# A change to a kernel

A Trainium2 kernel in raw Bass. Each change is traced through the code before it is run; then its result is given, and at the end why.

## The inputs

The reference program's inputs, by name, type and shape:

~~~text
x: float32 [16, 512, 256]
adj: int32 [16, 512, 512]
L0_gnn_Wq: float32 [256, 256]
L0_gnn_Wk: float32 [256, 256]
L0_gnn_Wv: float32 [256, 256]
L0_gnn_Wg: float32 [256, 512]
L0_gnn_bg: float32 [256]
L0_ffn_router_w: float32 [256, 8]
L0_ffn_Wg: float32 [8, 256, 512]
L0_ffn_Wu: float32 [8, 256, 512]
L0_ffn_Wd: float32 [8, 512, 256]
L0_ffn_Sg: float32 [256, 512]
L0_ffn_Su: float32 [256, 512]
L0_ffn_Sd: float32 [512, 256]
~~~

## The kernel

This version passes the check below. Parts that the changes do not touch are left out, as marked.

~~~python
from collections import namedtuple
from contextlib import ExitStack
import concourse.bass as bass
from concourse import mybir
P = 128
F32 = mybir.dt.float32
F32R = mybir.dt.float32r
BF16 = mybir.dt.bfloat16
I32 = mybir.dt.int32
U32 = mybir.dt.uint32
U16 = mybir.dt.uint16
ALU = mybir.AluOpType
ACT = mybir.ActivationFunctionType
AX_X = mybir.AxisListType.X
LN_EPS = 1e-5
MASKED = -1e30
BLOCK = 512
XW = 256 + 8
UNIT_AT = {"L0": 0, "M0": 1, "Q1": 2, "K1": 4, "V0": 6, "V1": 8, "C0": 10, "C1": 11, "R0": 12, "Z0": 14, "Z1": 15, "Z2": 16,
           "Z3": 17, "P0": 18, "P1": 19, "Q0": 22, "K0": 24, "X0": 29, "X1": 30}
HALVES = "QKV"
ACT_AT = {"exp": 5}
TURNED_BY_VECTOR = (14, 22)
DVE_AT = {"choose": 3, "mark": 4, "weigh": 6, "place": 14, "stat": 12, "var": 12, "bias0": 4, "bias1": 16, "gate": (17, 19),
          "x1": (18, 20), "stat2": (19, 21), "var2": 23}
POOL_AT = {"diff": 8, "x1": 10, "rstd": 12, "xn": 13, "rstd2": 24, "xn2": 25}
SCATTER_AT = {16 + j: j for j in range(8)}
SEAM_BANKS = {"L0": 5, "M0": 5, "C0": 4, "C1": 5, "R0": 4, "Z0": 5, "Z1": 4, "Z2": 5, "Z3": 4, "X0": 5, "X1": 4}
LAST_BANKS = {"L0": 5, "M0": 4, "R0": 5}
SEAM_HEAD = 4
SEAM_BEHIND = {"M0": "L0", "C1": "M0", "R0": "C0", "Z0": "C1", "Z1": "R0", "Z2": "Z0", "Z3": "Z1", "X0": "Z2", "X1": "Z3"}
LAST_BEHIND = {"L0": "X0", "M0": "X1", "R0": "L0"}
SEAM_RANKS = 14
SHARED_ORDER = (1, 0, 2)
SHARED_HIGH = {11: 1, 15: 0, 17: 2}
SHARED_LOW = {12: (1, 0), 13: (1, 1), 16: (0, 0), 17: (0, 1), 22: (2, 0), 24: (2, 1)}
FIRST_HIGH, FIRST_LOW = 24, 26
COUNT, SPLIT, TABLES, HALF_TABLES = 7, 8, 9, 10
Attention = namedtuple("Attention", "sync tensor scalar vector pool unit RT s_done t_free t_full pv s_rt g_full g_free "
                                    "s_st s_ref s_xnst")
Experts = namedtuple("Experts", "sync tensor scalar vector pool count")
def seam(nb, slots, count, slot, step, prepare=None):
    for b in range(-1, nb):
        for p in range(slots):
            slot(b, p)
            if prepare is not None and b == nb - 1:
                prepare(p)
    for p in range(SEAM_HEAD):
        slot(nb, p)
    groups = [[(nb, p), (nb, p + 1)] for p in range(SEAM_HEAD, slots, 2)] + [[(nb + 1, 0)]]
    groups += [[(nb + 1, p), (nb + 1, p + 1)] for p in range(1, slots - 1, 2)]
    for n in range(count):
        for q in range(4):
            step(n, q)
            if 4 * n + q < len(groups):
                for b, p in groups[4 * n + q]:
                    slot(b, p)
def attention_phase(nc, sems, held, banks, x, adj, wqkv, wgate, bg, router_w, xn_dram, x1_dram, xt2_dram, xg_dram,
                    ident, msum, xn2, xs, idx, s_scat, region):
    NB, N, D = x.shape
    NT = N // P
    NH = 8
    DK = D // NH
    KF = D // P
    HPT = P // DK
    SCALE = float(DK) ** -0.5
    E = router_w.shape[1]
    TURN = 3
    EXP = 1
    EVAC = 4
    PV = 12
    BACK = 21
    RING = 8
    GRP = 4
    TB_ = 2 * GRP
    HALF = 2 * P
    POS = NH * NT
    if True:
        def sb(name, shape, dt=F32):
            return held.enter_context(nc.sbuf_tensor(name, shape, dt))
        def sem(name):
            return sems.enter_context(nc.semaphore(name))
        S = banks[0:2]
        T = banks[2:4]
        C = banks[4]
        G = banks[5:8]
        QH, QL, KH, KL = range(4)
        SR = 3 * DK
        qk = sb("qk", [P, KF, 4, N], F32R)
        wqkv_h = sb("wqkv_h", [P, KF, 3 * D], F32R)
        wqkv_l = sb("wqkv_l", [P, KF, 3 * D], F32R)
        xn = sb("xn", [P, NT, D])
        adj_i = sb("adj_i", [P, 2, N], I32)
        xt_h0, xt_l0 = (sb(name, [P, KF, N], F32R) for name in ("xt_h0", "xt_l0"))
# ... lines 95 to 194 left out
        RT_MAX = NT
        RT_IX = RT_MAX + NT
        RT_EF = RT_IX + 1
        RT_OH = RT_EF + 1
        RT_MB = RT_OH + 1
        RT_DL = RT_MB + 1
        RT_MSD = RT_DL + 1
        RT_EA = RT_MSD + 1
        RT_W0 = RT_EA + 1
        RT_W1 = RT_W0 + 3
        RT_MS = RT_W1 + 1
        RT_PICK = RT_MS + 1
        RT_SLOT = RT_PICK + 1
        RT_IDX = RT_SLOT + 1
        RT = RT_IDX
# ... lines 210 to 213 left out
        UNITS = {p: name for name, p in sorted(UNIT_AT.items(), key=lambda x: x[1])}
        ORDER = list(UNITS.values())
        NU = len(ORDER)
        HI = [u for u in ORDER if u[0] in "PQKC"]
        EARLY = [u for u in ORDER if UNIT_AT[u] < UNIT_AT["C0"]]
        PIECES = {p: [] for p in range(POS)}
        END_AT = {}
        for u in ORDER:
            n_pieces = 2 if u[0] in HALVES else 1
            for piece in range(n_pieces):
                PIECES[UNIT_AT[u] + piece].append((u, piece, piece == n_pieces - 1))
            END_AT[u] = UNIT_AT[u] + n_pieces - 1
        DONE = {p: [u for u in ORDER if END_AT[u] == p] for p in range(POS)}
        def has(b, name, att, pre, post):
            kind = name[0]
            return (late(b) if kind in "RLM" else att if kind == "V" or name in ("Q1", "K1") else
                    post if kind in "CZX" else pre)
        def late(b):
            return b >= 2 if isinstance(b, int) else True
        def unit(b, name):
            return (b + 1) * NU + ORDER.index(name)
        def bank(b, name):
            if b >= NB:
                return banks[(SEAM_BANKS if b == NB else LAST_BANKS)[name]]
            return G[unit(b, name) % 3]
        def hi_index(b, name):
            return (b + 1) * len(HI) + HI.index(name)
        def flags(b):
            return (b + 1) % 2, 0 <= b < NB, b < NB - 1, 1 <= b <= NB
        def behind(b, p, lag, att):
            if p >= lag:
                return b, p - lag, att
            before = att if not isinstance(b, int) else 0 < b <= NB
            return b - 1, p - lag + POS, before
        def copied(n, by_vector):
            whole, rest = n // POS, n % POS
            v = whole * len(TURNED_BY_VECTOR) + sum(p < rest for p in TURNED_BY_VECTOR)
            return v if by_vector else n - v
        def tile_of(p):
            return p // 16, p // 8 % 2, p % GRP, 2 * (p // 8 % 2) + p % 8 // GRP
        def pieces(b, p):
            if b == 0:
                return [u for u in PIECES[p] if u[0] not in EARLY]
            if b == NB and p == UNIT_AT["R0"]:
                return [u for u in PIECES[p] if u[0] != "R0"]
            if b == NB and p == SEAM_RANKS:
                return [("R0", 0, True)] + PIECES[p]
            return PIECES[p]
        def done(b, p):
            return [u for u in DONE.get(p, []) if b != 0 or u not in EARLY]
        def first(b):
            return isinstance(b, int) and b == -1
        def send_head(eng, r, part=range(3)):
            m, j = r // HPT, r % HPT
            for rows in part:
                a, c = [(QH, KH), (QL, KH), (QH, KL)][rows]
                eng.dma_start(f32(stack[DK * rows:DK * rows + DK, r, :, :]),
                              f32(qk[DK * j:DK * j + DK, m, a:c + 1:c - a, :])).then_inc(s_ref[r], 16)
        def sync(sp):
# ... lines 273 to 280 left out
            def refs(batch, unit_done, heads):
                for r in heads:
                    sp.wait_ge(g_free, unit_done)
                    send_head(sp, r)
            def begin(b):
                par, att, pre, post = flags(b)
                B = b + 1
                A = b - 1
# ... lines 289 to 311 left out
                if att:
                    sp.wait_ge(s_full, b * POS)
                    sp.nop().then_inc(s_held_sp, 1)
                    refs(b, unit(b, "K1") + 1, range(GRP, NH))
            def end(b):
                par, att, pre, post = flags(b)
                B = b + 1
                A = b - 1
# ... lines 320 to 354 left out
        def tensor(pe):
            pe.wait_ge(s_const, 9)
            def split(out, lh, ll, rh, rl, first, last):
                pe.matmul(out, lh, rh, start=first, stop=False)
                pe.matmul(out, lh, rl, start=False, stop=False)
                return pe.matmul(out, ll, rh, start=False, stop=last)
            def turn(out, src, kf):
                for i in range(NT):
                    last = pe.transpose(out[:, P * i:P * i + P], src[:, i, P * kf:P * kf + P], ident[:, :])
                return last
            def do_unit(b, par, name, piece, end):
                B, A = b + 1, b - 1
# ... lines 367 to 369 left out
                if piece == 0 and not (isinstance(b, int) and b == -1 and ORDER.index(name) < 2):
                    if b == NB + 1 and name != "R0":
                        pe.wait_ge(g_free, unit(NB, LAST_BEHIND[name]) + 1)
                    elif b == NB + 1:
                        pe.wait_ge(g_free, unit(b, LAST_BEHIND[name]) + 1)
                    elif b == NB and name in SEAM_BEHIND:
                        pe.wait_ge(g_free, unit(b, SEAM_BEHIND[name]) + 1)
                    elif b < NB:
                        pe.wait_ge(g_free, unit(b, name) - 2)
                    elif name == "L0":
                        pe.wait_ge(g_free, unit(b, name) - 1)
                if name[0] == "P":
# ... lines 382 to 423 left out
                elif name[0] == "M":
                    pe.wait_ge(g_free, unit(b, "L0") + 1)
                    last = pe.transpose(o[:, 0:P], lgt[:, :], ident[:, :])
                elif name[0] == "R":
# ... lines 428 to 437 left out
            def at(b, p):
# ... lines 439 to 476 left out
                if was and ep % TB_ == 0:
                    g, r = ep // 16, ep // TB_ % 2
                    if ep == 0:
                        pe.wait_ge(g_free, unit(eb, "V1") + 1)
                    if r == 0 and not (isinstance(eb, int) and eb == 0 and g == 0):
                        pe.wait_ge(s_norm, eb * 2 + g)
                    pe.wait_ge(t_free, copied(eb * POS + ep + TB_, False))
                    if any(ep <= q < ep + TB_ for q in TURNED_BY_VECTOR):
                        pe.wait_ge(t_freev, copied(eb * POS + ep + TB_, True))
                    for kt in range(NT):
                        for j in range(GRP):
                            last = pe.matmul(C[DK * j:DK * j + DK, HALF * r:HALF * r + HALF],
                                             v[:, kt, GRP * g + j, :], pt[r][:, j, kt, :],
                                             start=kt == 0, stop=kt == NT - 1)
                    last.then_inc(pv, 1)
                eb, ep, was = behind(b, p, BACK + 1, att)
                if was and ep % 16 == 0:
                    g = ep // 16
                    pe.wait_ge(s_ct, eb * 2 + g + 1)
                    for i in range(NT):
                        last = pe.transpose(C[:, P * i:P * i + P], ct[g][:, P * i:P * i + P], ident[:, :])
                    last.then_inc(b_full, 1)
            return at
        def scalar(act):
            zf = z[:, :, :].rearrange("p i d -> p (i d)")
            df = diff[:, :, :].rearrange("p i d -> p (i d)")
            def evacuate(b, par, name):
                B, A = b + 1, b - 1
                o = bank(b, name)
                k = int(name[1])
                act.wait_ge(g_full, unit(b, name) + 1)
                if name[0] in "ZLM":
                    act.wait_ge(g_free, unit(b, name))
                if name[0] == "P":
                    act.activation(xt_h[par][:, k, :], o[:, :], ACT.Copy).then_inc(g_hi, 1)
                elif name[0] in "QK":
                    if name[0] == "Q":
                        for h in range(GRP * k, GRP * k + GRP):
                            act.wait_ge(s_ref[h], (B - k) * 48)
                    act.activation(qk[:, k, QH if name[0] == "Q" else KH, :], o[:, :], ACT.Copy).then_inc(g_hi, 1)
                elif name[0] == "Z":
                    act.wait_ge(s_st, A * 32)
                    act.activation(z[:, k, :], o[:, 0:D], ACT.Tanh, scale=0.5).then_inc(g_free, 1)
                elif name[0] == "C":
                    act.activation(ct_h[:, k, :], o[:, :], ACT.Copy).then_inc(g_hi, 1)
                elif name[0] == "L":
                    act.wait_ge(g_full, unit(b - 1, "M0") + 1)
                    act.activation(lgt[:, :], o[:, 0:P], ACT.Copy).then_inc(g_free, 1)
                elif name[0] == "M":
                    act.wait_ge(s_rt, (b - 2) * RT)
                    act.activation(lg[:, :, :], o[:, 0:P].rearrange("p (i c) -> p i c", c=DK)[:, :, 0:E],
                                   ACT.Copy).then_inc(g_free, 1)
            def pass_by(b, name):
                act.wait_ge(g_full, unit(b, name) + 1)
                if name in HI:
                    act.wait_ge(g_hi, hi_index(b, name))
                else:
                    act.wait_ge(g_free, unit(b, name))
                act.nop().then_inc(g_hi if name in HI else g_free, 1)
            def second_choice(A):
                act.wait_ge(s_rt, A * RT + RT_DL)
                act.activation(el[:, :], dl[:, :], ACT.Exp).then_inc(s_el, 1)
            def at(b, p):
                par, att, pre, post = flags(b)
                A = b - 1
                if first(b) and p == UNIT_AT["P0"] + 1:
                    act.wait_ge(s_w, 80)
                    act.activation(wqkv_h[:, 0, :], zf[:, 0:3 * D], ACT.Copy).then_inc(s_set, 1)
                    act.activation(wqkv_h[:, 1, :], df[:, 0:3 * D], ACT.Copy).then_inc(s_set, 1)
                if first(b) and p == UNIT_AT["P1"] + 2:
                    act.activation(wg_h[:, :, :], x1[:, :, :], ACT.Copy).then_inc(s_set, 1)
                for name in ["L0"] if b > NB and p == 0 else [] if b > NB and p == 1 else done(b, p - 1):
                    if name[0] in "RVX":
                        pass
                    elif has(b, name, att, pre, post):
                        evacuate(b, par, name)
                    else:
                        pass_by(b, name)
                eb, ep, was = behind(b, p, EVAC, att)
                if was and ep not in TURNED_BY_VECTOR:
                    n = eb * POS + ep
                    act.wait_ge(t_full, n + 1)
                    if ep % TB_ == 0 and (not isinstance(eb, int) or eb > 0 or ep >= 16):
                        act.wait_ge(pv, eb * 4 + ep // TB_ - 1)
                    g, r, j, tq = tile_of(ep)
                    act.activation(pt[r][:, j, :, P * (tq % 2):P * (tq % 2) + P],
                                   T[ep % 2][:, :].rearrange("p (k q) -> p k q", q=P),
                                   ACT.Copy).then_inc(t_free, 1)
                eb, ep, was = behind(b, p, EXP, att)
                if was:
                    n = eb * POS + ep
                    i = ep % RING
                    g, r, j, tq = tile_of(ep)
                    if ep % 16 == 0 and (not isinstance(eb, int) or eb > 0):
                        act.wait_ge(s_norm, eb * 2 + g - 1)
                    act.wait_ge(s_done, n + 1)
                    act.activation(pf[i][:, :], pf[i][:, :], ACT.Exp, bias=nmax[:, i:i + 1], scale=-1.0,
                                   accum_out=den[:, g, tq, j:j + 1]).then_inc(p_exp, 1)
                eb, ep, was = behind(b, p, BACK, att)
                if was and ep % 16 == 0:
                    g = ep // 16
                    act.wait_ge(pv, eb * 4 + 2 * g + 2)
                    if not (isinstance(eb, int) and eb == 0):
                        act.wait_ge(b_full, eb * 2 + g - 1)
                    act.activation(ct[g][:, :], C[:, :], ACT.Copy).then_inc(s_ct, 1)
                if p == ACT_AT["exp"] and late(b):
                    second_choice(b - 2)
                if first(b) and p == POS - 1:
                    par0, att0, pre0, post0 = flags(0)
                    for name in EARLY:
                        if has(0, name, att0, pre0, post0):
                            if name[0] != "V":
                                evacuate(0, par0, name)
                        else:
                            pass_by(0, name)
            return at
        def vector(dve):
            zf = z[:, :, :].rearrange("p i d -> p (i d)")
            df = diff[:, :, :].rearrange("p i d -> p (i d)")
            dve.memset(f32(pick2[:, :]), 0.0).then_inc(s_pick, 1)
            dve.wait_ge(s_pick, 1)
            dve.memset(f32(pick2[0:2, :]), 1.0).then_inc(s_set, 1)
            dve.memset(rw_wide[:, :, :], 0.0).then_inc(s_pick, 1)
            def split_qkv(k):
                dve.wait_ge(s_set, 2 + k)
                dve.tensor_tensor(wqkv_l[:, k, :], (df if k else zf)[:, 0:3 * D], f32(wqkv_h[:, k, :]),
                                  ALU.subtract).then_inc(s_lo, 1)
            def prepare():
                dve.memset(msum[:, :], 0.0).then_inc(s_rt0, 1)
                dve.wait_ge(s_const, 9)
                dve.tensor_scalar(xs_meta[:, :, 3], tok_i[:, :], -float(N), None, ALU.add).then_inc(s_rt0, 1)
                dve.tensor_copy(iota_e[:, :], iota_i[:, :]).then_inc(s_rt0, 1)
                dve.wait_ge(s_rt0, 3)
                dve.tensor_scalar(start_e[:, :], iota_e[:, :], float(region), None, ALU.mult).then_inc(s_rt0, 1)
                dve.tensor_copy(bgh[:, :], bgt[:, :]).then_inc(s_set, 1)
                dve.wait_ge(s_pick, 2)
# ... lines 613 to 622 left out
            def scores_mask(b, par, k):
                B = b + 1
                dve.wait_ge(s_adj, B * 32 + 16 * k + 16)
                if not isinstance(b, int) or b >= 1:
                    dve.wait_ge(s_done, b * POS)
                dve.tensor_scalar(bias_q[par][:, 2 * k:2 * k + 2, :], adj_i[:, :, :], 0.0, MASKED,
                                  ALU.is_equal, ALU.mult).then_inc(s_bias, 1)
            def first_batch():
                dve.wait_ge(s_x, 16)
                statistics(xn, stats, s_stat, 0, range(NT))
                variance(stats, mv, vr, s_stat, 0)
                dve.wait_ge(s_rstd, 1)
                for i in range(NT):
                    dve.tensor_scalar(xn[:, i, :], xn[:, i, :], mv[:, i, 0:1], rstd[:, i:i + 1],
                                      ALU.subtract, ALU.mult).then_inc(s_xn, 1)
            def low(b, par, name):
                B, A = b + 1, b - 1
                o = bank(b, name)
                k = int(name[1])
                if name[0] in "PQKC":
                    dve.wait_ge(g_hi, hi_index(b, name) + 1)
                else:
                    dve.wait_ge(g_full, unit(b, name) + 1)
                dve.wait_ge(g_free, unit(b, name))
                if name[0] == "P":
                    dve.tensor_tensor(xt_l[par][:, k, :], o[:, :], f32(xt_h[par][:, k, :]), ALU.subtract).then_inc(g_free, 1)
                elif name[0] in "QK":
                    hi, lo = (QH, QL) if name[0] == "Q" else (KH, KL)
                    dve.tensor_tensor(qk[:, k, lo, :], o[:, :], f32(qk[:, k, hi, :]), ALU.subtract).then_inc(g_free, 1)
                elif name[0] == "C":
                    dve.tensor_tensor(ct_l[:, k, :], o[:, :], f32(ct_h[:, k, :]), ALU.subtract).then_inc(g_free, 1)
                elif name[0] == "V":
                    if not isinstance(b, int) or b >= 1:
                        dve.wait_ge(pv, b * 4)
                        dve.nop().then_inc(s_held_dve, 1)
                    dve.tensor_copy(v[:, 2 * k:2 * k + 2, :, :].rearrange("p i h d -> p (i h) d"),
                                    o[:, :].rearrange("p (j d) -> p j d", d=DK)).then_inc(g_free, 1)
                elif name[0] == "X":
                    dve.wait_ge(s_mix, A * 4 + 3)
                    dve.nop().then_inc(s_held_dve, 1)
                    dve.tensor_copy(zf[:, N * k:N * k + N], o[:, :]).then_inc(g_free, 1)
                elif name[0] == "R":
                    dve.tensor_tensor(posb[:, :, :], o[:, 0:NT * E].rearrange("p (i e) -> p i e", e=E),
                                      start_e[:, :].rearrange("p (o e) -> p o e", o=1).to_broadcast([P, NT, E]),
                                      ALU.add).then_inc(g_free, 1)
            def skip(b, name):
                if name in HI:
                    dve.wait_ge(g_hi, hi_index(b, name) + 1)
                else:
                    dve.wait_ge(g_full, unit(b, name) + 1)
                dve.wait_ge(g_free, unit(b, name))
                dve.nop().then_inc(g_free, 1)
            def statistics(src, st, s, base, tiles):
                if 0 in tiles:
                    dve.wait_ge(s, base)
                for i in tiles:
                    dve.bn_stats(st[:, i, :], src[:, i, :]).then_inc(s, 1)
            def variance(st, m, va, s, base):
                dve.wait_ge(s, base + NT)
                dve.nop().then_inc(s_held_dve, 1)
                for i in range(NT):
                    dve.bn_aggr(m[:, i, :], st[:, i, :]).then_inc(s, 1)
                dve.wait_ge(s, base + 2 * NT)
                dve.tensor_scalar(va[:, :], m[:, :, 1], LN_EPS, None, ALU.add).then_inc(s, 1)
            def normalise(b, g):
                dve.wait_ge(b_full, b * 2 + g + 1)
                dve.wait_ge(p_exp, b * POS + 16 * g + 16)
                if g == 0 and (not isinstance(b, int) or b >= 1):
                    dve.wait_ge(s_d, b * 2)
                    dve.nop().then_inc(s_held_dve, 1)
                    dve.wait_ge(g_full, unit(b, "C1") + 1)
                    dve.nop().then_inc(s_held_dve, 1)
                dve.reciprocal(rden[:, g, :, :], den[:, g, :, :]).then_inc(s_den, 1)
                dve.wait_ge(s_den, b * 2 + g + 1)
                dve.tensor_tensor(c_tok[:, :, P * g:P * g + P].rearrange("p i (j d) -> p i j d", d=DK),
                                  C[:, :].rearrange("p (i j d) -> p i j d", j=GRP, d=DK),
                                  rden[:, g, :, :].rearrange("p i (j o) -> p i j o", o=1)
                                  .to_broadcast([P, NT, GRP, DK]), ALU.mult).then_inc(s_norm, 1)
            def choose(A):
                rt = A * RT
                dve.wait_ge(g_free, unit(A + 2, "M0") + 1)
                dve.wait_ge(s_rt, rt)
                dve.nop().then_inc(s_held_dve, 1)
# ... lines 706 to 712 left out
                dve.tensor_copy(ef[:, :, :], ix8[:, :, 0:2]).then_inc(s_rt, 1)
            def mark(A):
                rt = A * RT
                dve.wait_ge(s_rt, rt + RT_EF)
                oh = onehot[:, :, :]
                dve.tensor_tensor(oh, ef[:, :, :].rearrange("p i (k o) -> p (i k) o", o=1)
                                  .to_broadcast([P, 2 * NT, E]),
                                  iota_e[:, :].rearrange("p (o e) -> p o e", o=1)
                                  .to_broadcast([P, 2 * NT, E]), ALU.is_equal).then_inc(s_rt, 1)
                dve.wait_ge(s_rt, rt + RT_OH)
                ohk = oh.rearrange("p (i k) e -> p i k e", k=2)
                dve.tensor_tensor(mb[:, :, :], ohk[:, :, 0, :], ohk[:, :, 1, :], ALU.add).then_inc(s_rt, 1)
                dve.tensor_tensor(dl[:, :], mx8[:, :, 1], mx8[:, :, 0], ALU.subtract).then_inc(s_rt, 1)
                dve.wait_ge(s_rt, rt + RT_MB)
                dve.tensor_reduce(msd[:, :], mb[:, :, :].rearrange("p i e -> p e i"), AX_X,
                                  ALU.add).then_inc(s_rt, 1)
            def weigh(A):
                rt = A * RT
                wv = xs_meta[:, :, 0:2]
                dve.wait_ge(s_el, A + 1)
                dve.wait_ge(s_scat, A * 16 * 2 * NT)
                dve.tensor_scalar(ea[:, :], el[:, :], 1.0, None, ALU.add).then_inc(s_rt, 1)
                dve.wait_ge(s_rt, rt + RT_EA)
                dve.reciprocal(wv[:, :, 0], ea[:, :]).then_inc(s_rt, 1)
                dve.wait_ge(s_rt, rt + RT_W0)
                dve.tensor_copy(xs_meta[:, :, 2], ef[:, :, 0]).then_inc(s_rt, 1)
                dve.tensor_scalar(xs_meta[:, :, 3], xs_meta[:, :, 3], float(N), None, ALU.add).then_inc(s_rt, 1)
                dve.tensor_tensor(wv[:, :, 1], el[:, :], wv[:, :, 0], ALU.mult).then_inc(s_rt, 1)
            def place(b, par):
                rt = (b - 2) * RT
                dve.wait_ge(g_full, unit(b, "R0") + 1)
                low(b, par, "R0")
                dve.tensor_tensor(msum[:, :], msum[:, :], msd[:, :], ALU.add).then_inc(s_rt, 1)
                dve.wait_ge(g_free, unit(b, "R0") + 1)
                oh = onehot[:, :, :].rearrange("p (i k) e -> p i k e", k=2)
                dve.tensor_tensor(pick[:, :, :, :], oh, posb[:, :, :].rearrange("p i (o e) -> p i o e", o=1)
                                  .to_broadcast([P, NT, 2, E]), ALU.mult).then_inc(s_rt, 1)
                dve.wait_ge(s_rt, rt + RT_PICK)
                sv = slot[:, :]
                dve.tensor_reduce(sv, pick[:, :, :, :].rearrange("p i k e -> p (i k) e"), AX_X,
                                  ALU.add).then_inc(s_rt, 1)
                dve.wait_ge(s_rt, rt + RT_SLOT)
                dve.tensor_copy(idx[:, :, :].rearrange("p i k -> p (i k)"), sv).then_inc(s_rt, 1)
            def at(b, p):
                par, att, pre, post = flags(b)
                B, A = b + 1, b - 1
                if att:
                    n = b * POS + p
                    r = p % RING
                    tq = tile_of(p)[3]
                    if p - EVAC in TURNED_BY_VECTOR:
                        ep = p - EVAC
                        dve.wait_ge(t_full, b * POS + ep + 1)
                        if b > 0 or ep >= 16:
                            dve.wait_ge(pv, b * 4 + ep // TB_ - 1)
                        gv, rv, jv, tv = tile_of(ep)
                        dve.tensor_copy(pt[rv][:, jv, :, P * (tv % 2):P * (tv % 2) + P],
                                        T[ep % 2][:, :].rearrange("p (k q) -> p k q", q=P)).then_inc(t_freev, 1)
                    dve.wait_ge(s_full, n + 1)
                    if p == 0:
                        dve.wait_ge(s_bias, b * 2 + 2)
                    if not isinstance(b, int) or b > 0 or p >= RING:
                        dve.wait_ge(t_full, n + 1 - RING)
                    dve.nop().then_inc(s_held_dve, 1)
                    dve.tensor_tensor_reduce(pf[r][:, :], S[p % 2][:, :], bias_q[1 - par][:, tq, :], -SCALE,
                                             -3.0 * MASKED, ALU.add, ALU.min,
                                             nmax[:, r:r + 1]).then_inc(s_done, 1)
                for name in done(b, p - 2):
                    if name[0] in "PQKC" and has(b, name, att, pre, post):
                        low(b, par, name)
                    elif name[0] in "PQKC" or (name == "R0" and not late(b)):
                        skip(b, name)
                for name in done(b, p - 1):
                    if name[0] in "VX" and has(b, name, att, pre, post):
                        low(b, par, name)
                    elif name[0] in "VX":
                        skip(b, name)
                eb, ep, was = behind(b, p, BACK + 2, att)
                if was and ep % 16 == 0:
                    normalise(eb, ep // 16)
                if first(b):
                    if p == UNIT_AT["P0"] - 3:
                        first_batch()
                    if p in (UNIT_AT["P0"] + 1, UNIT_AT["P0"] + 2):
                        split_qkv(p - UNIT_AT["P0"] - 1)
                    if p == UNIT_AT["P1"] + 2:
                        scores_mask(b, par, 0)
                    if p == END_AT["K0"] + 3:
                        scores_mask(b, par, 1)
                    if p == POS - 1:
                        par0, att0, pre0, post0 = flags(0)
                        for name in EARLY:
                            if has(0, name, att0, pre0, post0):
                                low(0, par0, name)
                        prepare()
                    return
                if pre and p == DVE_AT["stat"]:
                    dve.wait_ge(s_x, B * 16 + 16)
                    statistics(xn, stats, s_stat, B * (2 * NT + 1), range(NT))
                if pre and p == DVE_AT["var"]:
                    dve.wait_ge(s_xn, B * NT)
                    variance(stats, mv, vr, s_stat, B * (2 * NT + 1))
                if pre and p in (DVE_AT["bias0"], DVE_AT["bias1"]):
                    scores_mask(b, par, 0 if p == DVE_AT["bias0"] else 1)
                for half in range(2):
                    hs = slice(half * NT * D // 2, (half + 1) * NT * D // 2)
                    if post and p == DVE_AT["gate"][half]:
                        dve.wait_ge(g_free, unit(b, "Z3" if half else "Z1") + 1)
                        dve.wait_ge(s_d, A * 2 + 2)
                        dve.scalar_tensor_tensor(out=df[:, hs], in0=zf[:, hs], scalar=1.0, in1=df[:, hs],
                                                 op0=ALU.add, op1=ALU.mult).then_inc(s_mix, 1)
                    if post and p == DVE_AT["x1"][half]:
                        dve.wait_ge(s_mix, A * 4 + 2 * half + 1)
                        x1f = x1[:, :, :].rearrange("p i d -> p (i d)")
                        dve.scalar_tensor_tensor(out=x1f[:, hs], in0=df[:, hs], scalar=0.5, in1=x1f[:, hs],
                                                 op0=ALU.mult, op1=ALU.add).then_inc(s_mix, 1)
                    if post and p == DVE_AT["stat2"][half]:
                        dve.wait_ge(s_mix, A * 4 + 2 * half + 2)
                        statistics(x1, stats2, s_stat2, A * (2 * NT + 1), (2 * half, 2 * half + 1))
                if post and p == DVE_AT["var2"]:
                    dve.wait_ge(s_xn2, A * NT)
                    variance(stats2, mv2, vr2, s_stat2, A * (2 * NT + 1))
                if late(b) and p == DVE_AT["choose"]:
                    choose(b - 2)
                if late(b) and p == DVE_AT["mark"]:
                    mark(b - 2)
                if late(b) and p == DVE_AT["weigh"]:
                    weigh(b - 2)
                if late(b) and p == DVE_AT["place"]:
                    place(b, par)
            return at
        def pool(pool):
# ... lines 845 to 861 left out
            def scatter(A, j):
                if j == 0:
                    pool.wait_ge(s_rt, A * RT + RT_IDX)
                    pool.nop().then_inc(s_held_pool, 1)
                    pool.wait_ge(s_halves, A * 2 + 2)
                    pool.wait_ge(s_gap, 1)
                i, k = j // 2, j % 2
                pool.indirect_dma_start(
                    out=xg_dram, out_offset=bass.IndirectOffsetOnAxis(ap=idx[:, i, k:k + 1], axis=0),
                    in_=xs[:, i, :], in_offset=None).then_inc(s_scat, 16)
            def at(b, p):
                par, att, pre, post = flags(b)
                B, A = b + 1, b - 1
                if p in SCATTER_AT and 2 <= b <= NB:
                    if att:
                        pool.wait_ge(s_full, b * POS + p)
# ... lines 878 to 921 left out
def ffn_phase(nc, sems, held, banks, att, w_dram, xt2_dram, x1_dram, xg_dram, out, ident, msum, s_scat, nb, slots,
              region, experts, inter):
    D = out.shape[1]
    TOKENS = nb * BLOCK
    KF = D // P
    MT = inter // P
    NT = BLOCK // P
    SH = nb
    HB = BLOCK // 2
    NHALF = experts - 1
    NF = ((2 * TOKENS + experts * (HB - 1)) // HB - NHALF) // 2
    NPAIR = NHALF // 2
    NL = NF + NPAIR
    NR = NF + NHALF
    NBLK = SH + NR
    assert NHALF % 2 == 1 and 2 * NF + NHALF == (2 * TOKENS + experts * (HB - 1)) // HB
    GU = 2 * KF * inter
    WC = GU + MT * D
    CH = WC // 3
    assert CH == KF * inter == MT * D
    assert SH % 2 == 0 and NR % 2 == 1 and NT % 2 == 0
    MAXB = TOKENS // BLOCK
    def is_half(r):
        return r in (5, 11, 16, 22, 27, 33) or r == NR - 1
    def tiles(n):
        return NT // 2 if n >= SH and is_half(n - SH) else NT
    def place_of(r):
        halves = sum(is_half(q) for q in range(r))
        return halves if is_half(r) else r - halves
    def acc(r):
        return 16 * sum(tiles(SH + q) for q in range(r))
    assert sum(is_half(r) for r in range(NR)) == NHALF
    W0, W1, WE, WT = range(4)
    UNUSED = experts * region
    if True:
        def sb(name, shape, dt=F32):
            return held.enter_context(nc.sbuf_tensor(name, shape, dt))
        def sem(name):
            return sems.enter_context(nc.semaphore(name))
        GB, UB, TB, OB = banks[0:2], banks[2:4], banks[4:6], banks[6:8]
# ... lines 962 to 1025 left out
        RING = 4
# ... lines 1027 to 1060 left out
        TB_N = 20
        TH_N = 15
        K0 = 9
        K1 = K0 + 8
        TK = 5
        SW = 1
        def flags(n):
            return n % 2, n < SH, None if n == 0 else n <= SH, None if n == NBLK - 1 else n < SH - 1
        def flat(s):
            return xb[s][:, :, :].rearrange("p i w -> p (i w)")[:, 0:KF * BLOCK]
        def parts(n, shared):
            return 0 if shared else (n - SH) * 3 + 3
        def wslot(s, shared):
            return SW if shared else s
# ... lines 1075 to 1106 left out
            def run_of(t, n):
                return (t[n * BLOCK:n * BLOCK + BLOCK] if isinstance(n, int) else
                        t[bass.ds(n * BLOCK, BLOCK)]).rearrange("(i p) d -> p i d", i=NT)
            def load_shared(n, s):
                sp.dma_start(flat(s), xt2_dram[n] if isinstance(n, int) else
                             xt2_dram[bass.ds(n, 1)].rearrange("o p c -> p (o c)")).then_inc(s_xb[s], 16)
            def load_x1(n, s):
                sp.dma_start(x1b[s][:, :, :], run_of(x1_dram, n)).then_inc(s_x1b[s], 16)
            def load_weights(n, s):
                r = n - SH
                c = place_of(r)
                e = sp.value_load((htab_e if is_half(r) else tab_e)[0:1, c:c + 1], min_val=0, max_val=experts - 1)
                sp.dma_start(raw[s][:, :], w_dram[bass.ds(e, 1)].rearrange("o p c -> p (o c)")).then_inc(s_raw[s], 16)
            def load_routed(n, s):
                r, tl = n - SH, tiles(n)
                c = place_of(r)
                row = sp.value_load((htab_r if is_half(r) else tab_r)[0:1, c:c + 1], min_val=0,
                                    max_val=UNUSED + (HB if is_half(r) else 0))
                tokens = xg_dram[bass.ds(row, P * tl)]
                halves = tokens.bitcast(U16).rearrange("t (h c) -> (t h) c", h=2)
                words = flat(s).bitcast(U16).rearrange("p (k w) -> p k w", k=KF)
                sp.dma_start_transpose(words[:, :, 0:2 * P * tl], halves[:, 0:D]).then_inc(s_xb[s], 16)
                sp.dma_start(xm[s][:, 0:tl, :], f32(tokens)[:, XW - 4:XW].rearrange("(i p) c -> p i c", p=P)
                             ).then_inc(s_xm[s], 16)
            def weights(now):
                for h in range(len(att.s_ref)):
                    if h // 4 == (0 if now == (0, 1) else 1):
                        sp.wait_ge(att.s_ref[h], nb * 48)
                for part in now:
                    c = slice(CH * part, CH * part + CH)
                    sp.dma_start(raw[SW][:, c], w_dram[experts, :, c]).then_inc(s_raws[part], 16)
            def first():
                sp.wait_ge(att.s_st, (nb - 2) * 32)
                sp.wait_ge(att.s_done, (nb - 1) * slots)
                load_shared(0, 0)
            def second():
                sp.wait_ge(att.s_done, nb * slots)
                load_shared(1, 1)
                sp.wait_ge(att.pv, nb * 4)
                load_x1(0, 0)
                load_x1(1, 1)
# ... lines 1148 to 1192 left out
            def end():
                for t in range(2):
                    sp.wait_ge(s_yb[t], SH // 2 * 16)
            return weights, first, second, body, end
        def tensor(pe):
            def split(out_, lh, ll, rh, rl, first, last):
                pe.matmul(out_, lh, rh, start=first, stop=False)
                pe.matmul(out_, lh, rl, start=False, stop=False)
                return pe.matmul(out_, ll, rh, start=False, stop=last)
# ... lines 1202 to 1220 left out
            def down(n, s, shared):
# ... lines 1222 to 1224 left out
                for j in range(2):
                    if n == 0:
                        pe.wait_ge(att.g_free, att.unit(nb, "L0"))
                    else:
                        pe.wait_ge(s_y[j], n)
# ... lines 1230 to 1237 left out
            def count_tokens():
                pe.wait_ge(s_ones, 1)
                pe.wait_ge(att.s_rt, nb * att.RT)
                pe.wait_ge(att.g_free, att.unit(nb + 1, "R0") + 1)
                pe.matmul(TB[0][:, 0:experts], fones[:, :], msum[:, :], start=True, stop=True).then_inc(s_cnt, 1)
            def quarter(n, q):
                s, shared, before, after = flags(n)
                if n == COUNT and q == 0:
                    count_tokens()
                gate_up(n, s, q, shared)
                if q == 1:
                    if before is not None:
                        down(n - 1, 1 - s, before)
                if n == NBLK - 1 and q == MT - 1:
                    down(n, s, False)
            return quarter
        def scalar(act):
            def high(n, s):
                act.wait_ge(s_xb[s], (n - s) * 8 + 16)
                if n >= 2:
                    act.wait_ge(u_full, (n - 1) * MT)
                cols = P * tiles(n)
                for k in range(KF):
                    act.activation(xh[s][:, k, 0:cols], flat(s)[:, BLOCK * k:BLOCK * k + cols],
                                   ACT.Copy).then_inc(x_hi, 1)
# ... lines 1263 to 1275 left out
            def silu(n, s, m):
                k0 = n * MT + m
                cols = P * tiles(n)
                act.wait_ge(g_full, k0 + 1)
                if not (isinstance(k0, int) and k0 < 2):
                    act.wait_ge(s_am, k0 - 1)
                act.activation(sg[m % 2][:, 0:cols], GB[m % 2][:, 0:cols], ACT.Silu).then_inc(s_sg, 1)
                act.wait_ge(s_am, k0 + 1)
                act.activation(ah[s][:, m, 0:cols], am[m % 2][:, 0:cols], ACT.Copy).then_inc(s_ah, 1)
            def prepare(p):
                if p == FIRST_HIGH:
                    high(0, 0)
            def quarter(n, q):
                s, shared, before, after = flags(n)
                silu(n, s, q)
                if q == 1:
                    if after is not None:
                        high(n + 1, 1 - s)
                    if before is False:
                        out_(n - 1, 1 - s, n <= SH + 2)
                if n == NBLK - 1 and q == MT - 1:
                    out_(n, s, False)
            return prepare, quarter
        def vector(dve):
            step = [0]
            def chain(ins):
                step[0] += 1
                ins.then_inc(s_tb, 1)
                dve.wait_ge(s_tb, step[0])
            def over(a, shape, pattern):
                return a.rearrange(pattern, o=1).to_broadcast(shape)
            def high(s, part):
                c = slice(CH * part, CH * part + CH)
                dve.tensor_copy(wh[s][:, c], raw[s][:, c]).then_inc(s_wh, 1)
            def low(s, part, before):
                dve.wait_ge(s_wh, before + part + 1)
                c = slice(CH * part, CH * part + CH)
                dve.tensor_tensor(wl[s][:, c], raw[s][:, c], f32(wh[s][:, c]), ALU.subtract).then_inc(s_wl, 1)
            def low_half(s, part, half):
                c = slice(CH * part + CH // 2 * half, CH * part + CH // 2 * (half + 1))
                dve.wait_ge(s_wh, SHARED_ORDER.index(part) + 1)
                made = dve.tensor_tensor(wl[s][:, c], raw[s][:, c], f32(wh[s][:, c]), ALU.subtract)
                if half == 1:
                    made.then_inc(s_wl, 1)
            def high_routed(n, s, part):
                dve.wait_ge(s_raw[s], (n - SH - s) * 8 + 16)
                if not (isinstance(n, int) and n == SH):
                    if part < 2:
                        dve.wait_ge(u_full, (n - 1) * MT)
                    else:
                        dve.wait_ge(y_full, (n - 1) * 2)
                high(s, part)
            def low_routed(n, s, part):
                low(s, part, parts(n, False))
            def low_x(n, s):
                for k in range(KF):
                    dve.wait_ge(x_hi, n * 2 + k + 1)
                    cols = P * tiles(n)
                    dve.tensor_tensor(xl[s][:, k, 0:cols], flat(s)[:, BLOCK * k:BLOCK * k + cols], f32(xh[s][:, k, 0:cols]), ALU.subtract).then_inc(x_lo, 1)
            def mul(n, s, m):
                k0 = n * MT + m
                dve.wait_ge(u_full, k0 + 1)
                dve.wait_ge(s_sg, k0 + 1)
                if not (isinstance(k0, int) and k0 < 2):
                    dve.wait_ge(s_al, k0 - 1)
                cols = P * tiles(n)
                dve.tensor_tensor(am[m % 2][:, 0:cols], sg[m % 2][:, 0:cols], UB[m % 2][:, 0:cols],
                                  ALU.mult).then_inc(s_am, 1)
                dve.wait_ge(s_ah, k0 + 1)
                dve.tensor_tensor(al[s][:, m, 0:cols], am[m % 2][:, 0:cols], f32(ah[s][:, m, 0:cols]),
                                  ALU.subtract).then_inc(s_al, 1)
            def out_shared(n, s):
                dve.wait_ge(s_x1b[s], (n - s) * 8 + 16)
                if not isinstance(n, int) or n >= 2:
                    dve.wait_ge(s_yb[s], (n - s) * 8)
                for j in range(2):
                    dve.wait_ge(y_full, n * 2 + j + 1)
                    dve.tensor_tensor(yb[s][:, 2 * j:2 * j + 2, :], OB[j][:, :].rearrange("p (i d) -> p i d", d=D),
                                      x1b[s][:, 2 * j:2 * j + 2, :], ALU.add).then_inc(s_y[j], 1)
# ... lines 1355 to 1373 left out
            def count_blocks():
# ... lines 1375 to 1385 left out
                dve.memset(ones_e[:, :], 1.0).then_inc(s_k, 1)
                dve.wait_ge(s_k, K1)
                dve.tensor_scalar(est[:, :], ef[:, :], float(region), None, ALU.mult).then_inc(s_k, 1)
                dve.tensor_scalar(jr[:, :], jf[:, :], float(BLOCK), None, ALU.mult).then_inc(s_k, 1)
                dve.wait_ge(s_k, K1 + 2)
                dve.wait_ge(s_cnt, 1)
                chain(dve.tensor_copy(cnt[:, :], TB[0][:, 0:experts]))
                def count_over(limits, result):
                    chain(dve.tensor_tensor(cmp[:, :, :], over(cnt[:, :], [P, experts, MAXB], "p (e o) -> p e o"),
                                            over(limits[:, :], [P, experts, MAXB], "p (o k) -> p o k"), ALU.is_gt))
                    chain(dve.tensor_reduce(result[:, :], cmp[:, :, :], AX_X, ALU.add))
                count_over(kf_, nblk)
                count_over(kh_, full)
            def split_blocks():
                chain(dve.tensor_tensor(odd[:, :], nblk[:, :], full[:, :], ALU.subtract))
                chain(dve.tensor_tensor_scan(rank[:, :], ones_e[:, :], odd[:, :], 0.0, ALU.mult, ALU.add))
                chain(dve.scalar_tensor_tensor(out=lone[:, :], in0=rank[:, :], scalar=float(NHALF), in1=odd[:, :],
                                               op0=ALU.is_le, op1=ALU.mult))
                chain(dve.tensor_tensor(full[:, :], nblk[:, :], lone[:, :], ALU.subtract))
                chain(dve.tensor_tensor_scan(cum[:, :], ones_e[:, :], full[:, :], 0.0, ALU.mult, ALU.add))
                chain(dve.tensor_tensor(base[:, :], cum[:, :], full[:, :], ALU.subtract))
                chain(dve.scalar_tensor_tensor(out=shift[:, :], in0=base[:, :], scalar=float(BLOCK), in1=est[:, :],
                                               op0=ALU.mult, op1=ALU.subtract))
            def locate_blocks():
                jb = over(jf[:, :], [P, NL, experts], "p (j o) -> p j o")
                dve.tensor_tensor(ge0[:, :, :], jb, over(base[:, :], [P, NL, experts], "p (o e) -> p o e"),
                                  ALU.is_ge).then_inc(s_k, 1)
                chain(dve.tensor_tensor(ge1[:, :, :], jb, over(cum[:, :], [P, NL, experts], "p (o e) -> p o e"),
                                        ALU.is_ge))
                dve.wait_ge(s_k, K1 + 3)
                chain(dve.tensor_tensor(ge0[:, :, :], ge0[:, :, :], ge1[:, :, :], ALU.subtract))
                chain(dve.tensor_tensor(rows[:, :, :], over(jr[:, :], [P, NL, experts], "p (j o) -> p j o"),
                                        over(shift[:, :], [P, NL, experts], "p (o e) -> p o e"), ALU.subtract))
            def tables():
# ... lines 1420 to 1422 left out
                dve.tensor_tensor(ge1[:, :, :], ge0[:, :, :], over(ef[:, :], [P, NL, experts], "p (o e) -> p o e"),
                                  ALU.mult).then_inc(s_k, 1)
                dve.wait_ge(s_k, K1 + 6)
                dve.tensor_reduce(tef[:, :], ge1[:, :, :], AX_X, ALU.add).then_inc(s_k, 1)
                chain(dve.tensor_reduce(jr[:, :], rows[:, :, :], AX_X, ALU.add))
                dve.wait_ge(s_k, K1 + 7)
                chain(dve.tensor_tensor(trf[:, :], trf[:, :], jr[:, :], ALU.add))
                chain(dve.tensor_copy(tab_r[:, :], trf[:, :]))
                dve.tensor_copy(ends[:, :], tstart[:, :]).then_inc(s_k, 1)
                dve.wait_ge(s_k, K1 + 8)
                chain(dve.tensor_copy(tab_e[:, :], tef[:, :]))
                assert step[0] == TB_N, step
# ... lines 1435 to 1465 left out
            def prepare(p):
                if p in SHARED_HIGH:
                    part = SHARED_HIGH[p]
                    if part == SHARED_ORDER[0]:
                        dve.wait_ge(att.g_full, att.unit(nb - 1, "V1") + 1)
                        dve.wait_ge(att.s_xnst, nb * 16)
                    else:
# ... lines 1473 to 1509 left out
def f32(t):
    return t.bitcast(F32)
def program(nc, x, adj, wqkv, wgate, bg, router_w, w_all, out):
# ... lines 1513 to 1518 left out
    xn_dram = nc.dram_tensor("xn_dram", (tokens, d), F32, kind="Internal").ap()
    x1_dram = nc.dram_tensor("x1_dram", (tokens, d), F32, kind="Internal").ap()
    xt2_dram = nc.dram_tensor("xt2_dram", (nb, P, n * d // P), F32, kind="Internal").ap()
    xg_dram = nc.dram_tensor("xg_dram", (experts * region + BLOCK, XW), I32, kind="Internal").ap()
    with ExitStack() as ctx:
        def sb(name, shape, dt=F32):
            return ctx.enter_context(nc.sbuf_tensor(name, shape, dt))
# ... lines 1526 to 1530 left out
        banks = [ctx.enter_context(nc.psum_tensor(f"bank{i}", [P, 512], F32)) for i in range(8)]
        s_scat = ctx.enter_context(nc.semaphore("s_scat"))
# ... lines 1533 to 1562 left out
            def _(pe):
                seam(nb, slots, ffn.count, att.tensor(pe), ffn.tensor(pe))
            @block.scalar
            def _(act):
                slot = att.scalar(act)
                prepare, step = ffn.scalar(act)
                seam(nb, slots, ffn.count, slot, step, prepare)
            @block.vector
            def _(dve):
                slot = att.vector(dve)
                prepare, step = ffn.vector(dve)
                seam(nb, slots, ffn.count, slot, step, prepare)
            @block.gpsimd
            def _(pool):
                slot, scatter = att.pool(pool)
                for b in range(-1, nb + 2):
                    for p in range(slots):
                        slot(b, p)
                ffn.pool(pool, scatter)
def kernel(x, adj, L0_gnn_Wq, L0_gnn_Wk, L0_gnn_Wv, L0_gnn_Wg, L0_gnn_bg, L0_ffn_router_w,
# ... lines 1583 to 1586 left out
    def rows(w):
        w = np.asarray(w)
        e, k, n = w.shape
        return w.reshape(e, k // P, P, n).transpose(0, 2, 1, 3).reshape(e, P, k // P * n)
# ... lines 1591 to 1602 left out
    for name, a in arrays.items():
        a = np.ascontiguousarray(a)
        in_map[f"in_{name}"] = a
        args.append(nc.dram_tensor(f"in_{name}", a.shape, mybir.dt.from_np(a.dtype), kind="ExternalInput").ap())
    nb, n, d = arrays["x"].shape
    out = nc.dram_tensor("out_x", (nb * n + BLOCK, d), F32, kind="ExternalOutput").ap()
# ... lines 1609 to 1612 left out
~~~

## The check

Each version is built for the chip and then run in the instruction-level simulator with its race detector on. The run must end, and the outputs must be finite and agree with the reference within bounds. A version can fail by a data race, a semaphore race, a deadlock, NaN or inf, wrong values, a read of memory that it has not written, or a refusal by the build. The simulator fills memory that was never written with NaN and refuses most reads of bytes that still belong to an earlier tile. The race detector takes semaphore waits and drains, with what follows from them, as order. Queue order serves between TensorE's matmuls and transposes, except in the row-tile case below; on another engine it does not order a compute instruction's write after an earlier compute instruction's read, whatever the distance. It also counts as data races, when nothing orders them, two engines on one PSUM bank and 32-partition quadrant, reads included; two matmuls from different row tiles of one tiling mode into one bank and quadrant; and two Pool instructions in which different Q7 cores both read or both write the same 16 partitions, the cores being counted from each operand's start partition. A wait on an engine's compute instruction covers its earlier compute instructions. Most reads of SBUF or PSUM bytes last written under another tensor's name are refused, padding included.

## Change 1, to the kernel above

~~~diff
--- before.py
+++ after.py
@@ -16,18 +16,18 @@
 MASKED = -1e30
 BLOCK = 512
 XW = 256 + 8
-UNIT_AT = {"L0": 0, "M0": 1, "Q1": 2, "K1": 4, "V0": 6, "V1": 8, "C0": 10, "C1": 11, "R0": 12, "Z0": 14, "Z1": 15, "Z2": 16,
+UNIT_AT = {"Q1": 0, "L0": 2, "M0": 3, "K1": 4, "V0": 6, "V1": 8, "C0": 10, "C1": 11, "R0": 12, "Z0": 14, "Z1": 15, "Z2": 16,
            "Z3": 17, "P0": 18, "P1": 19, "Q0": 22, "K0": 24, "X0": 29, "X1": 30}
 HALVES = "QKV"
-ACT_AT = {"exp": 5}
+ACT_AT = {"exp": 7}
 TURNED_BY_VECTOR = (14, 22)
-DVE_AT = {"choose": 3, "mark": 4, "weigh": 6, "place": 14, "stat": 12, "var": 12, "bias0": 4, "bias1": 16, "gate": (17, 19),
+DVE_AT = {"choose": 5, "mark": 6, "weigh": 8, "place": 14, "stat": 12, "var": 12, "bias0": 4, "bias1": 16, "gate": (17, 19),
           "x1": (18, 20), "stat2": (19, 21), "var2": 23}
 POOL_AT = {"diff": 8, "x1": 10, "rstd": 12, "xn": 13, "rstd2": 24, "xn2": 25}
 SCATTER_AT = {16 + j: j for j in range(8)}
 SEAM_BANKS = {"L0": 5, "M0": 5, "C0": 4, "C1": 5, "R0": 4, "Z0": 5, "Z1": 4, "Z2": 5, "Z3": 4, "X0": 5, "X1": 4}
 LAST_BANKS = {"L0": 5, "M0": 4, "R0": 5}
-SEAM_HEAD = 4
+SEAM_HEAD = 6
 SEAM_BEHIND = {"M0": "L0", "C1": "M0", "R0": "C0", "Z0": "C1", "Z1": "R0", "Z2": "Z0", "Z3": "Z1", "X0": "Z2", "X1": "Z3"}
 LAST_BEHIND = {"L0": "X0", "M0": "X1", "R0": "L0"}
 SEAM_RANKS = 14
@@ -545,7 +545,7 @@
                     act.activation(wqkv_h[:, 1, :], df[:, 0:3 * D], ACT.Copy).then_inc(s_set, 1)
                 if first(b) and p == UNIT_AT["P1"] + 2:
                     act.activation(wg_h[:, :, :], x1[:, :, :], ACT.Copy).then_inc(s_set, 1)
-                for name in ["L0"] if b > NB and p == 0 else [] if b > NB and p == 1 else done(b, p - 1):
+                for name in done(b, p - 1) + ["L0"] if b > NB and p == UNIT_AT["L0"] else [] if b > NB and p == UNIT_AT["M0"] else done(b, p - 1):
                     if name[0] in "RVX":
                         pass
                     elif has(b, name, att, pre, post):
~~~

### Trace

**1. Diff, hunk by hunk.**
- `UNIT_AT`: Q1 moves from slots 2-3 to 0-1, L0 from 0 to 2, M0 from 1 to 3. `ORDER` becomes Q1, L0, M0, K1, ..., which alters `unit()`, `bank()`, the G bank rotation and the counts of `g_full`/`g_free`.
- `ACT_AT["exp"]` goes 5 to 7. `choose`/`mark`/`weigh` go 3/4/6 to 5/6/8 (`s_rt`, `s_el`).
- `SEAM_HEAD` goes 4 to 6, so the seam groups shift.
- The scalar name list for b > NB: L0 is evacuated in slot 2 after `done(b, 1)`, and slot 3 is empty.

**2. Unit numbers.** NU is 19. Now idx Q1=0, L0=1, M0=2, K1=3; the rest are unchanged. Three G banks rotate, and `pe.wait_ge(g_free, unit(b, name) - 2)` requires unit-3 to be freed. For b=-1 the exempt pair is Q1 and L0, and M0 waits for 0. That is consistent with three banks.

**3. Is qk half 1 overwritten too early?** Q1 high now runs in act slot 2. It waits `act.wait_ge(s_ref[h], (B - k) * 48)`, which for k=1 is b*48, so heads 4-7 of all earlier batches have been copied out. Low waits on `g_hi`, which follows. K1 still comes after Q1. This closes on the `s_ref` wait.

**4. Router chain in a middle batch.** L0 is evacuated in act slot 3, M0 in act slot 4, choose is in dve slot 5 (waits M0+1), mark 6, exp 7 (waits RT_DL), weigh 8 (waits `s_el`). Each producer is in an earlier slot, and place at 14 stays last. No cycle there.

**5. Middle batch, slot 3.** Act's L0 waits `g_free >= unit(L0)`, so Q1 must be freed by dve `low` in slot 3, which stands after `dve.wait_ge(s_full, n + 1)`. PE's M0 in slot 3 waits for L0+1. Whether PE issues the slot 3 scores before M0 is in omitted lines of `at`; this stays open and nothing is rested on it.

**6. Batch NB.** L0 on bank 5 waits `g_free >= unit - 1` = (NB+1)*19, so every earlier-batch unit is freed, which covers bank 5. M0 waits for L0. Slots 0-5 run without FFN steps, so act slot 3 gets Q1 skipped by dve slot 3. The FFN `down(0)` waits for `unit(nb, "L0")`, now one higher, also satisfied inside the head. The last T evacuation (slot 3) and the last C copy (slot 5) are in the head. Closed.

**7. Seam groups.** Pairs of batch nb from p=6, 8, ..., 30 are 13 groups, index 0-12. Index 13 is (nb+1,0), index 14 is (nb+1,1),(nb+1,2), index 15 is (nb+1,3),(nb+1,4). Each engine that goes through `seam` (PE, ACT, DVE) runs group i after `step` i. R0 at nb+1 comes around index 19-20, before step 28 with `count_tokens`, so that count holds.

**8. Conditional list.** `+` binds before the conditional, so slot 2 gives [Q1, L0], slot 3 gives [], slot 4 gives [M0]. No unit is lost or doubled.

**9. Is L0 in act slot (nb+1,2) able to proceed?** Q1 takes `pass_by`, which as a HI unit increments only `g_hi`. Then `evacuate` for L0 executes `act.wait_ge(g_free, unit(b, name))`, with value (nb+2)*19+1. Units through X1 of nb supply (nb+2)*19. The missing one is Q1's, from dve `skip`, whose only place for Q1 is `for name in done(b, p - 2)`. END_AT["Q1"]=1, so this is dve slot (nb+1,3), in group 15. Previously L0 was unit index 0 and needed only X1 of nb, freed in an earlier slot.

**10. Can dve reach group 15?** It must first finish step 15 (n=3, q=3). `mul(3, s, 3)` has k0=15 and waits `dve.wait_ge(s_sg, k0 + 1)` = 16. The 16th `s_sg` comes from act `silu(3, s, 3)`, in act's step 15, after act's group 14, where act is stopped. The cycle is act slot (nb+1,2) → dve slot (nb+1,3) → dve step 15 → act step 15 → act slot (nb+1,2). The vector `quarter` is left out, so the placing of `mul` is not seen. If it lagged a quarter the cycle would open, but act's `silu` waits for `s_am` k0+1 in its own quarter, which fits `mul` in the same quarter.

**11. Weighing.** No data hazard was found in the moved accesses. The early L0 evacuation at nb+1 now depends on a Q1 release that dve makes one FFN step later, on every schedule. The second doubt (step 5) would also be a hang. The forecast is a deadlock.

Verdict before the run: it deadlocks (chance of passing: 8 in 100).

### Result

The version deadlocked.

~~~text
DeadlockException: Deadlock detected!
simulate(): machine quiescent with 7 timeline(s) still parked — deadlock:
  Core 0: DVE waits for ACT, ACT waits for DVE.
  Core 0: DVE is stuck at I-26581 (EventSemaphore, just before kernel.py:1342): s_sg (Sem180) is 15 and must be >= 16. ACT I-20296 (Activation, kernel.py:1282) would add 1, but comes 3 instructions after I-20292, where ACT is stuck; 204 more instructions would add to it.
  Core 0: ACT is stuck at I-20292 (EventSemaphore, just before kernel.py:524): g_free (Sem114) is 342 and must be >= 343. DVE I-26587 (EventSemaphore, just before kernel.py:1342) would add 1, but comes 3 instructions after I-26581, where DVE is stuck; 17 more instructions would add to it.
  Core 0: PL is stuck at I-30446 (EventSemaphore, just before kernel.py:869): s_rt (Sem140) is 330 and must be >= 352. DVE I-26597 (Max, kernel.py:707) would add 1, but comes 8 instructions after I-26581, where DVE is stuck; 21 more instructions would add to it.
  Core 0: PE is stuck at I-11553 (Matmult, kernel.py:426): g_free (Sem114) is 342 and must be >= 344. ACT I-20293 (Activation, kernel.py:524) would add 1, but comes 1 instruction after I-20292, where ACT is stuck; 17 more instructions would add to it.
  Core 0: SP is stuck at I-943 (EventSemaphore, just before kernel.py:1190): s_y0 (Sem185) is 3 and must be >= 4. ACT I-20668 (Activation, kernel.py:1273) would add 1, but comes 227 instructions after I-20292, where ACT is stuck; 51 more instructions would add to it.
~~~

## Trying a fix

Steps 9 and 10 found this: ACT's wait for 343 on `g_free`, at 342, is L0 in slot (nb+1,2); DVE's wait for 16 on `s_sg`, at 15, is `mul(3, s, 3)`. L0 must be evacuated in slot 3, where DVE skips Q1, as in other batches.

~~~diff
--- before.py
+++ after.py
@@ -546,5 +546,5 @@
                 if first(b) and p == UNIT_AT["P1"] + 2:
                     act.activation(wg_h[:, :, :], x1[:, :, :], ACT.Copy).then_inc(s_set, 1)
-                for name in done(b, p - 1) + ["L0"] if b > NB and p == UNIT_AT["L0"] else [] if b > NB and p == UNIT_AT["M0"] else done(b, p - 1):
+                for name in done(b, p - 1):
                     if name[0] in "RVX":
                         pass
~~~

ACT finishes step 15 before L0 in group 15, so DVE can finish its step and skip Q1 there. PE's M0 waits in the same group, after PE's step 15 has fed both engines; M0 is evacuated in slot 4, before `choose` in slot 5. The risk is a wait in the left-out PE or FFN lines, or a race in the moved router work that the deadlock hid. The earlier batches already ran this order, which weighs for a pass. Chance of passing: 84 in 100.

The patched version passed the check.

The pass bears out the ring: with L0 evacuated in ACT slot 3, no wait of this build is left unmet; the patched version was not run on a chip. It cures the fault, renumbering kept, but gives up the tail's early evacuation of L0. "L0 must be evacuated in slot 3" is too strong: DVE's `skip` could instead release Q1 in slot (nb+1,2), in the group of ACT's L0.

## Why change 1 failed

The deciding rule comes from the code: each engine runs its stream in order, so a wait cannot be met by an increment that stands behind another engine's wait for something that the first engine does only after its own wait. Before the change L0 was index 0 of its batch, and its wait needed only the releases through X1 of nb. A chip would hang too, since the Trainium skill (Debugging Trainium Hangs) lists unsatisfiable waits as a cause.

The trace in hindsight. Steps 9 and 10 decided it, and both hold.

Step 10 rested on the unseen vector `quarter`; DVE stopped at the `s_sg` wait confirms that `mul` precedes group 15. Step 5 left the order of PE's scores and M0 open; the first run got past every middle batch, so that doubt did not hang, and the patched version has the same slots there. The `count_tokens` order of step 7 was not reached in the first run; the patched version ran through it and passed.

To carry over. When units are renumbered in a kernel with a cumulative release count, find for each wait the engine and slot that release the new preceding unit, in the skipped tail batch too, and check that nothing the releasing engine must finish before that release needs an increment that the waiting engine makes only after its wait, interleaved steps included.
